# A change to a kernel

A Trainium2 kernel in raw Bass for eight cores. Each change is traced through the code before it is run; then its result is given, and at the end why.

## The inputs

From the reference program:

~~~python
kernel_name = 'mk_prb_d1_jaxref_1024_f81179'
def setup_inputs(seed: int = 0):
    np.random.seed(seed)
    _w = jnp.asarray
    def _L0_attn_setup():
        import jax, jax.numpy as jnp
        import numpy as np
        H = 16
        EPS = 1e-12
        def _l2norm(t):
            n = jnp.sqrt(jnp.sum(t * t, axis=-1, keepdims=True))
            return t / jnp.maximum(n, EPS)
        key = jax.random.key(seed)
        ks = jax.random.split(key, 7)
        B, L, D = (2, 2048, 1024)
        s = 0.02
        return {'x': jax.random.normal(ks[0], (B, L, D), dtype=jnp.float32), 'Wq': jax.random.normal(ks[1], (D, D), dtype=jnp.float32) * s, 'Wk': jax.random.normal(ks[2], (D, D), dtype=jnp.float32) * s, 'Wv': jax.random.normal(ks[3], (D, D), dtype=jnp.float32) * s, 'Wo': jax.random.normal(ks[4], (D, D), dtype=jnp.float32) * s, 'Wb': jax.random.normal(ks[5], (D, H), dtype=jnp.float32) * s, 'bb': jnp.zeros((H,), dtype=jnp.float32)}
    _L0_attn_in = _L0_attn_setup()
    def _L0_ffn_setup():
        import jax, jax.numpy as jnp
        import numpy as np
        MAX_VAL = 100.0
        key = jax.random.key(seed)
        k1, k2, k3 = jax.random.split(key, 3)
        B, S, D_IN, D_OUT = (4, 8192, 1024, 1024)
        x = jax.random.normal(k1, (B, S, D_IN), dtype=jnp.float32)
        weights = jax.random.normal(k2, (D_OUT, D_IN), dtype=jnp.float32)
        scale = jnp.ones((D_OUT,), dtype=jnp.float32)
        bias = jax.random.normal(k3, (D_OUT,), dtype=jnp.float32)
        return {'x': x, 'weights': weights, 'scale': scale, 'bias': bias}
    _L0_ffn_in = _L0_ffn_setup()
    _d = {
        "L0_attn_x": _L0_attn_in["x"],
        "L0_attn_Wq": _L0_attn_in["Wq"],
        "L0_attn_Wk": _L0_attn_in["Wk"],
        "L0_attn_Wv": _L0_attn_in["Wv"],
        "L0_attn_Wo": _L0_attn_in["Wo"],
        "L0_attn_Wb": _L0_attn_in["Wb"],
        "L0_attn_bb": _L0_attn_in["bb"],
        "L0_ffn_weights": _L0_ffn_in["weights"],
        "L0_ffn_scale": _L0_ffn_in["scale"],
        "L0_ffn_bias": _L0_ffn_in["bias"],
    }
    _x0 = _d["L0_attn_x"]
    _d["L0_attn_x"] = jax.random.normal(jax.random.fold_in(jax.random.key(seed), 1), (16, 2048, 1024), dtype=_x0.dtype)
    del _x0
    return _d
~~~

## The kernel

This version passes the check below. Parts that the changes do not touch are left out, as marked.

~~~python
import numpy as np
import concourse.bass as bass
import concourse.mybir as mybir
from concourse.bass_utils import run_bass_kernel_spmd
F32 = mybir.dt.float32
BF16 = mybir.dt.bfloat16
AF = mybir.ActivationFunctionType
ALU = mybir.AluOpType
AX = mybir.AxisListType
D = 1024
H = 16
DH = 64
NT = D // 128
PAIRS = H // 2
TL = 128
LN_EPS = 1e-5
L2_EPS = 1e-12
CLIP = 100.0
LEAD = 4
XS = 4
XNS = 2
XTS = 5
KS = 5
QS = 4
OS = 6
CS = 2
def mixed(t):
    if t <= LEAD:
        return []
    if t < LEAD + 4:
        u = t - LEAD - 1
        return [2 * u, 2 * u + 1]
    return [t - 2]
def bank_tables(ntl):
    number, bank_of, before, latest = {}, {}, {}, {}
    def add(key, bank, name, count):
        number[key] = len(number)
        bank_of[key] = bank
        before[key] = latest.get(bank)
        latest[bank] = (name, count)
    def first(kind, name, t):
        for j in range(2):
            add((kind, t, j), 2 * t + j, name, 2 * t + j + 1)
    rot = [0]
    def turn(key, name, count):
        add(key, rot[0] % 7, name, count)
        rot[0] += 1
    def pair(kind, name, t):
        for j in range(2):
            turn((kind, t, j), name, 2 * t + j + 1)
    add(("x", 0), 4, "x_turned", 1)
    add(("x", 1), 5, "x_turned", 2)
    add(("f", 0), 4, "scale_ev", 1)
    add(("f", 1), 5, "scale_ev", 2)
# ... lines 55 to 69 left out
    def score(t):
        for i in range(4):
            turn(("s", t, i), "masked", 4 * t + i + 1)
    def context(t):
        for half in range(2):
            turn(("c", t, half), "ctx_ev", 2 * t + half + 1)
    last = ntl - 1
    turn(("b", LEAD), "z_done", 2)
    pair("k", "kh_done", LEAD)
    pair("q", "qh_done", LEAD)
    turn(("v", LEAD, 0), "v_ev", 2 * LEAD + 1)
    turn(("b", LEAD + 1), "z_done", 3)
    turn(("v", LEAD, 1), "v_ev", 2 * LEAD + 2)
    score(0)
    pair("y", "y_ev", LEAD)
    for t in range(LEAD + 1, last):
        a = mixed(t)[-1]
        early = t < LEAD + 4
        s = a if early else t - 1
        score(s)
        context(s - 1)
        pair("k", "kh_done", t)
        pair("q", "qh_done", t)
        turn(("b", t + 1), "z_done", t + 1 - LEAD + 2)
        if early:
            pair("w", "w_add", s - 1)
        pair("v", "v_ev", t)
# ... lines 97 to 100 left out
        pair("w", "w_add", a)
    score(last - 1)
    context(last - 2)
    pair("k", "kh_done", last)
    pair("q", "qh_done", last)
    pair("v", "v_ev", last)
    pair("w", "w_add", last - 2)
# ... lines 108 to 116 left out
def build_program(NB=2, L=2048):
    CH = L // TL
    NTL = NB * CH
    LAST = NTL - 1
    nc = bass.Bass("TRN2", target_bir_lowering=False)
    x_hbm = nc.dram_tensor("x", [NB * L, D], F32, kind="ExternalInput").ap()
    wq_hbm = nc.dram_tensor("wq", [D, D], F32, kind="ExternalInput").ap()
    wk_hbm = nc.dram_tensor("wk", [D, D], F32, kind="ExternalInput").ap()
    wv_hbm = nc.dram_tensor("wv", [D, D], F32, kind="ExternalInput").ap()
    wo_hbm = nc.dram_tensor("wo", [D, D], F32, kind="ExternalInput").ap()
    wb_hbm = nc.dram_tensor("wb", [128, NT * H], F32, kind="ExternalInput").ap()
    bb_hbm = nc.dram_tensor("bb", [1, H], F32, kind="ExternalInput").ap()
    wfT_hbm = nc.dram_tensor("wfT", [D, D], F32, kind="ExternalInput").ap()
    fsc_hbm = nc.dram_tensor("fsc", [1, D], F32, kind="ExternalInput").ap()
    fbi_hbm = nc.dram_tensor("fbi", [1, D], F32, kind="ExternalInput").ap()
    out_hbm = nc.dram_tensor("out", [NB * L, D], F32, kind="ExternalOutput").ap()
    Wq = nc.alloc_sbuf_tensor("Wq", [128, NT * D], BF16)
    Wk = nc.alloc_sbuf_tensor("Wk", [128, NT * D], BF16)
    Wv = nc.alloc_sbuf_tensor("Wv", [128, NT * D], BF16)
    Wo = nc.alloc_sbuf_tensor("Wo", [128, NT * D], BF16)
    Wf = nc.alloc_sbuf_tensor("Wf", [128, NT * D], BF16)
    Wb = nc.alloc_sbuf_tensor("Wb", [128, NT * H], BF16)
    bb = nc.alloc_sbuf_tensor("bb_all", [128, H], F32)
    bias = nc.alloc_sbuf_tensor("bias_all", [128, D], F32)
    scale = nc.alloc_sbuf_tensor("scale_all", [128, D], BF16)
    ident = nc.alloc_sbuf_tensor("ident", [128, TL], BF16)
    mask = nc.alloc_sbuf_tensor("mask", [128, TL], BF16)
    iota = nc.alloc_sbuf_tensor("iota", [128, TL], F32)
    eps = nc.alloc_sbuf_tensor("eps", [128, 1], F32)
    xf = nc.alloc_sbuf_tensor("xf", [128, XS * D], F32)
    xn = nc.alloc_sbuf_tensor("xn", [128, XNS * D], BF16)
    xnT = nc.alloc_sbuf_tensor("xnT", [128, XTS * D], BF16)
    kh = nc.alloc_sbuf_tensor("kh", [128, KS * D], BF16)
    kT = nc.alloc_sbuf_tensor("kT", [128, KS * D], BF16)
    qh = nc.alloc_sbuf_tensor("qh", [128, QS * D], BF16)
    qT = nc.alloc_sbuf_tensor("qT", [128, KS * D], BF16)
    vt = nc.alloc_sbuf_tensor("vt", [128, KS * D], BF16)
    sT = nc.alloc_sbuf_tensor("sT", [128, 2 * D], BF16)
    ctxT = nc.alloc_sbuf_tensor("ctxT", [128, CS * D], BF16)
    Sb = nc.alloc_sbuf_tensor("Sb", [128, 2 * 512], BF16)
    outt = nc.alloc_sbuf_tensor("outt", [128, OS * D], F32)
    sq = nc.alloc_sbuf_tensor("sq", [128, 2 * 512], F32)
    bn = nc.alloc_sbuf_tensor("bn", [128, 12], F32)
    mv = nc.alloc_sbuf_tensor("mv", [128, 4 * 2], F32)
    lnv = nc.alloc_sbuf_tensor("lnv", [128, 4], F32)
    rstd = nc.alloc_sbuf_tensor("rstd", [128, 4], F32)
    nmr = nc.alloc_sbuf_tensor("nmr", [128, 4], F32)
    zb = nc.alloc_sbuf_tensor("zb", [128, LEAD * H], F32)
    ez = nc.alloc_sbuf_tensor("ez", [128, LEAD * H], F32)
    lz = nc.alloc_sbuf_tensor("lz", [128, LEAD * H], F32)
    beta = nc.alloc_sbuf_tensor("beta", [128, LEAD * H], F32)
    ssk = nc.alloc_sbuf_tensor("ssk", [128, 2 * H], F32)
    lnk = nc.alloc_sbuf_tensor("lnk", [128, 2 * H], F32)
    rk = nc.alloc_sbuf_tensor("rk", [128, 2 * H], F32)
    fk = nc.alloc_sbuf_tensor("fk", [128, 2 * H], F32)
    ssq = nc.alloc_sbuf_tensor("ssq", [128, 2 * H], F32)
    lnq = nc.alloc_sbuf_tensor("lnq", [128, 2 * H], F32)
    rq = nc.alloc_sbuf_tensor("rq", [128, 2 * H], F32)
    pS = nc.alloc_psum_tensor("pS", [128, 512], F32)
    pB = [nc.alloc_psum_tensor(f"pB{i}", [128, 512], F32) for i in range(7)]
    banks = [p[:, :] for p in pB] + [pS[:, :]]
    fill, bank_of, before = bank_tables(NTL)
    def new_sem(name):
        return nc.alloc_semaphore(name=name)
# ... lines 181 to 184 left out
    wk_landed = [new_sem(f"wk_landed{i}") for i in range(NT)]
    wq_landed = [new_sem(f"wq_landed{i}") for i in range(NT)]
    wv_landed = [new_sem(f"wv_landed{i}") for i in range(NT)]
    wo_landed = [new_sem(f"wo_landed{i}") for i in range(NT)]
    wf_landed = [new_sem(f"wf_landed{i}") for i in range(NT)]
    wb_landed = new_sem("wb_landed")
    bb_landed = new_sem("bb_landed")
    bias_row_landed = new_sem("bias_row_landed")
    scale_row_landed = new_sem("scale_row_landed")
    bias_parts = new_sem("bias_parts")
    x_added = [new_sem(f"x_added{i}") for i in range(OS)]
    stored = [new_sem(f"stored{i}") for i in range(OS)]
    bank_full = new_sem("bank_full")
# ... lines 198 to 206 left out
    guard_k = new_sem("guard_k")
# ... lines 208 to 217 left out
    sq_done = new_sem("sq_done")
# ... lines 219 to 221 left out
    frees = {n: new_sem(n) for n in ("x_turned", "z_done", "kh_done", "qh_done", "v_ev", "y_ev", "w_add", "scale_ev", "bias_ev",
                                      "masked", "ctx_ev")}
# ... lines 224 to 227 left out
    def slot(buf, t, n, c0=0, c1=D):
        return buf[:, (t % n) * D + c0:(t % n) * D + c1]
    def turns(t, n, first=0):
        return 16 * len(range(first + (t - first) % n, t + 1, n))
    def bank(key):
        return banks[bank_of[key]]
    def beta_count(t):
        return 1 if t < LEAD else t - LEAD + 2
    def last_in_batch(t):
        return t % CH == CH - 1
    def pe_program(pe):
        def claim(key):
            if before[key] is not None:
                name, count = before[key]
                pe.wait_ge(frees[name], count)
            return bank(key)
        def xnT_ready(t):
            if t < LEAD:
                pe.wait_ge(frees["x_turned"], t + 1)
            else:
                pe.wait_ge(xnT_landed[t % XTS], turns(t, XTS, LEAD))
        def turn_x(t):
            pe.wait_ge(affine, t + 1)
            dst = bank(("x", t)).bitcast(BF16)
            for i in range(NT):
                ins = pe.transpose(dst[:, i * 128:i * 128 + 128], slot(xn, t, XNS, i * 128, i * 128 + 128),
                                   ident[:, :])
            ins.then_inc(bank_full, 1)
        def slices(kind, W, tiles, there=None):
# ... lines 257 to 271 left out
        def spread_scale():
            pe.wait_ge(ident_done, 2)
            pe.wait_ge(scale_row_landed, 16)
            for j in range(2):
                pe.matmul(claim(("f", j)), ones_row, scale_row[:, j * 512:j * 512 + 512],
                          start=True, stop=True).then_inc(bank_full, 1)
        def spread_bias(j):
            pe.wait_ge(bias_parts, 5)
            b = claim(("g", j))
            for i in range(3):
                ins = pe.matmul(b, ones_row, bias_row[i][:, j * 512:j * 512 + 512], start=(i == 0), stop=(i == 2))
            ins.then_inc(bank_full, 1)
        def value_slice(di):
            if di == 3:
                spread_scale()
            if di >= 4 and di - 2 < LEAD:
                turn_x(di - 2)
            if di >= 6:
                spread_bias(di - 6)
            pe.wait_ge(wv_landed[di], 16)
        def ffn_slice(di):
            pe.wait_ge(sign_done, di + 1)
        def key_slice(di):
            pe.wait_ge(wk_landed[di], 16)
        def first_keys():
            for lo, hi in ((0, 5), (5, NT)):
                for t in range(2):
                    for di in range(lo, hi):
                        if t == 0:
                            key_slice(di)
                        for j in range(2):
                            key = ("k", t, j)
                            if di == 0:
                                claim(key)
                            ins = pe.matmul(bank(key), slot(xnT, t, XTS, di * 128, di * 128 + 128),
                                            Wk[:, di * D + j * 512:di * D + j * 512 + 512],
                                            start=(di == 0), stop=(di == NT - 1))
                            if di == NT - 1:
                                ins.then_inc(bank_full, 1)
        def query_slice(di):
            pe.wait_ge(wq_landed[di], 16)
        def first_betas():
            b = claim(("b", 0))
            pe.wait_ge(wb_landed, 16)
            for t in range(LEAD):
                for di in range(NT):
                    ins = pe.matmul(b[:, t * H:(t + 1) * H], slot(xnT, t, XTS, di * 128, di * 128 + 128),
                                    Wb[:, di * H:(di + 1) * H], start=(di == 0), stop=(di == NT - 1))
            ins.then_inc(bank_full, 1)
        def beta_logits(t):
            b = claim(("b", t))
            xnT_ready(t)
            for di in range(NT):
                ins = pe.matmul(b[:, 0:H], slot(xnT, t, XTS, di * 128, di * 128 + 128),
                                Wb[:, di * H:(di + 1) * H], start=(di == 0), stop=(di == NT - 1))
            ins.then_inc(bank_full, 1)
        def project(kind, W, t, j, ahead=None, at=2):
            b = claim((kind, t, j))
            for di in range(NT):
                if di == at and ahead is not None:
                    group_ready(*ahead)
                if di == 6 and ahead is not None:
                    queries_turned(ahead[0])
                ins = pe.matmul(b, slot(xnT, t, XTS, di * 128, di * 128 + 128),
                                W[:, di * D + j * 512:di * D + j * 512 + 512],
                                start=(di == 0), stop=(di == NT - 1))
            ins.then_inc(bank_full, 1)
        def mix_half(t, j, ahead=None):
            b = claim(("w", t, j))
            for c in range(PAIRS):
                p = 2 * (c % 4) + c // 4
                if c == 2 and ahead is not None:
                    group_ready(*ahead)
                if c == 6 and ahead is not None:
                    queries_turned(ahead[0])
                if j == 0 and c % 4 == 0:
                    pe.wait_ge(frees["ctx_ev"], 2 * t + c // 4 + 1)
                if t == 0 and j == 0:
                    pe.wait_ge(wo_landed[p], 16)
                ins = pe.matmul(b, slot(ctxT, t, CS, c * 128, c * 128 + 128),
                                Wo[:, p * D + j * 512:p * D + j * 512 + 512],
                                start=(c == 0), stop=(c == PAIRS - 1))
            ins.then_inc(bank_full, 1)
        def mix(t, ahead=None):
            mix_half(t, 0)
            mix_half(t, 1, ahead)
# ... lines 358 to 371 left out
        def queries_turned(s):
            if s is not None:
                pe.wait_ge(qT_landed[s % KS], turns(s, KS))
        def scores(t):
            for half in range(2):
                into = [bank(("s", t, 2 * half)), bank(("s", t, 2 * half + 1))]
                for i in range(4):
                    c0 = (t % KS) * D + (4 * half + i) * 128
                    for h01 in range(2):
                        rows = slice(64 * h01, 64 * h01 + 64)
                        for k01 in range(2):
                            ins = pe.matmul(into[h01][64 * k01:64 * k01 + 64, i * 128:(i + 1) * 128],
                                            kT[rows, c0 + 64 * k01:c0 + 64 * k01 + 64], qT[rows, c0:c0 + 128],
                                            start=True, stop=True)
                        if i == 3:
                            ins.then_inc(bank_full, 1)
        def context(t):
            first = t % CH == 0
            into = [bank(("c", t, 0)), claim(("c", t, 1))]
            if not first:
                for i in range(4):
                    for half in range(2):
                        p = 2 * i + half
                        for h01 in range(2):
                            head = slice(64 * h01, 64 * h01 + 64)
                            rows = slice(64 * (h01 ^ half), 64 * (h01 ^ half) + 64)
                            s0 = ((t - 1) % 2) * 512 + p * 64
                            c0 = (t % KS) * D + p * 128
                            pe.matmul(into[half][rows, i * 128:(i + 1) * 128], Sb[head, s0:s0 + 64],
                                      qT[head, c0:c0 + 128], start=(i == 0), stop=True, skip_group_check=True)
            for half in range(2):
                for i in range(4):
                    p = 2 * i + half
                    for h01 in range(2):
                        rows = slice(64 * (h01 ^ half), 64 * (h01 ^ half) + 64)
                        v0 = (t % KS) * D + p * 128 + 64 * h01
                        s0 = (p // 4) * D + h01 * 512 + (p % 4) * 128
                        ins = pe.matmul(into[half][rows, i * 128:(i + 1) * 128], vt[:, v0:v0 + 64],
                                        sT[:, s0:s0 + 128], start=(first and i == 0), stop=True, skip_group_check=True)
                ins.then_inc(bank_full, 1)
            if last_in_batch(t):
                return
            for p in range(PAIRS):
                for h01 in range(2):
                    rows = slice(64 * h01, 64 * h01 + 64)
                    c0 = (t % KS) * D + p * 128 + 64 * h01
                    ins = pe.matmul(pS[rows, 64 * p:64 * p + 64], kh[:, c0:c0 + 64], vt[:, c0:c0 + 64],
                                    start=False, stop=True, skip_group_check=True)
            ins.then_inc(state_full, 1)
# ... lines 421 to 439 left out
            project("q", Wq, t, 0)
            project("q", Wq, t, 1)
        t = LEAD
        beta_logits(t)
        project("k", Wk, t, 0)
        project("k", Wk, t, 1)
        project("q", Wq, t, 0)
        project("q", Wq, t, 1)
        project("v", Wv, t, 0)
        beta_logits(t + 1)
        project("v", Wv, t, 1, (0, None), at=6)
        scores(0)
        project("y", Wf, t, 0)
        project("y", Wf, t, 1, (1, 0))
        for t in range(LEAD + 1, LEAD + 4):
            u, a = mixed(t)
            scores(a)
            context(u)
            project("k", Wk, t, 0)
            project("k", Wk, t, 1)
            project("q", Wq, t, 0)
            project("q", Wq, t, 1)
            beta_logits(t + 1)
            mix(u)
            project("v", Wv, t, 0)
            project("v", Wv, t, 1, (a + 1, a))
# ... lines 466 to 470 left out
        for t in range(LEAD + 4, LAST):
            scores(t - 1)
            context(t - 2)
            project("k", Wk, t, 0)
            project("k", Wk, t, 1)
            project("q", Wq, t, 0)
            project("q", Wq, t, 1)
            beta_logits(t + 1)
            project("v", Wv, t, 0)
            project("v", Wv, t, 1)
            project("y", Wf, t, 0)
            project("y", Wf, t, 1)
            mix(t - 2, (t, t - 1))
        scores(LAST - 1)
        context(LAST - 2)
        project("k", Wk, LAST, 0)
        project("k", Wk, LAST, 1)
        project("q", Wq, LAST, 0)
        project("q", Wq, LAST, 1)
        project("v", Wv, LAST, 0)
# ... lines 491 to 500 left out
    def act_program(act):
        steps = [0]
        def settle(ins):
            steps[0] += 1
            ins.then_inc(act_step, 1)
            act.wait_ge(act_step, steps[0])
        def rstd_of(t):
            c = t % 4
            act.wait_ge(stats_done, t + 1)
            settle(act.activation(lnv[:, c:c + 1], mv[:, 2 * c + 1:2 * c + 2], AF.Ln, bias=eps[:, :]))
            act.activation(rstd[:, c:c + 1], lnv[:, c:c + 1], AF.Exp, scale=-0.5).then_inc(rstd_done, 1)
        def normalise(t):
            c = t % 4
            act.wait_ge(nmr_done, t - LEAD + 1)
            u = t - XNS
            if u < LEAD:
                act.wait_ge(bank_full, fill[("x", u)] + 1)
            else:
                act.wait_ge(xnT_landed[u % XTS], turns(u, XTS, LEAD))
            act.activation(slot(xn, t, XNS), slot(xf, t, XS), AF.Identity,
                           bias=nmr[:, c:c + 1], scale=rstd[:, c:c + 1]).then_inc(affine, 1)
        def xnT_evac(t):
            act.wait_ge(bank_full, fill[("x", t)] + 1)
            act.copy(slot(xnT, t, XTS), bank(("x", t)).bitcast(BF16)).then_inc(frees["x_turned"], 1)
        def beta_of(t, c0, c1):
            act.wait_ge(frees["z_done"], beta_count(t))
            settle(act.activation(ez[:, c0:c1], zb[:, c0:c1], AF.Exp, scale=-1.0))
            settle(act.activation(lz[:, c0:c1], ez[:, c0:c1], AF.Ln, bias=1.0))
            act.activation(beta[:, c0:c1], lz[:, c0:c1], AF.Exp, scale=-1.0).then_inc(beta_done, 1)
        def square(key, n):
            act.wait_ge(bank_full, fill[key] + 1)
            if n >= 2:
                act.wait_ge(sum_done, n - 1)
            act.activation(sq[:, (n % 2) * 512:(n % 2 + 1) * 512], bank(key), AF.Square).then_inc(sq_done, 1)
        def rk_of(t):
            c = slice((t % 2) * H, (t % 2 + 1) * H)
            act.wait_ge(guard_k, t + 1)
            settle(act.activation(lnk[:, c], ssk[:, c], AF.Ln))
            act.activation(rk[:, c], lnk[:, c], AF.Exp, scale=-0.5).then_inc(rk_done, 1)
        def rq_of(t):
            c = slice((t % 2) * H, (t % 2 + 1) * H)
            act.wait_ge(guard_q, t + 1)
            settle(act.activation(lnq[:, c], ssq[:, c], AF.Ln))
            act.activation(rq[:, c], lnq[:, c], AF.Exp, scale=-0.5).then_inc(rq_done, 1)
        def v_evac(t, j):
            key = ("v", t, j)
            act.wait_ge(bank_full, fill[key] + 1)
            act.copy(slot(vt, t, KS, j * 512, j * 512 + 512), bank(key)).then_inc(frees["v_ev"], 1)
        def ctx_evac(t, half):
            key = ("c", t, half)
            act.wait_ge(bank_full, fill[key] + 1)
            act.copy(slot(ctxT, t, CS, half * 512, half * 512 + 512), bank(key)).then_inc(frees["ctx_ev"], 1)
        def spad_evac(t):
            if last_in_batch(t):
                return
            act.wait_ge(state_full, t - t // CH + 1)
            act.copy(Sb[:, (t % 2) * 512:(t % 2 + 1) * 512], pS[:, :]).then_inc(spad_ev, 1)
# ... lines 558 to 587 left out
            n += 2
            rq_of(t)
        t = LEAD
        square(("k", t, 0), n)
        square(("k", t, 1), n + 1)
        beta_of(t, (t % LEAD) * H, (t % LEAD + 1) * H)
        rk_of(t)
        square(("q", t, 0), n + 2)
        square(("q", t, 1), n + 3)
        n += 4
        rq_of(t)
        v_evac(t, 0)
        v_evac(t, 1)
        beta_of(t + 1, ((t + 1) % LEAD) * H, ((t + 1) % LEAD + 1) * H)
        rstd_of(t + 2)
        normalise(t + 2)
        for t in range(LEAD + 1, NTL):
            u = mixed(t)[0]
            ctx_evac(u, 0)
            ctx_evac(u, 1)
            spad_evac(u)
            square(("k", t, 0), n)
            square(("k", t, 1), n + 1)
            rk_of(t)
            square(("q", t, 0), n + 2)
            square(("q", t, 1), n + 3)
            n += 4
            rq_of(t)
            v_evac(t, 0)
            v_evac(t, 1)
            if t + 1 < NTL:
                beta_of(t + 1, ((t + 1) % LEAD) * H, ((t + 1) % LEAD + 1) * H)
            if t + 2 < NTL:
                rstd_of(t + 2)
                normalise(t + 2)
# ... lines 623 to 630 left out
    def dve_program(v):
        def stats(t):
            c = t % 4
            v.wait_ge(x_landed[t % XS], turns(t, XS))
            if t > 0:
                v.wait_ge(stats_done, t)
            v.bn_stats(bn[:, 0:6], slot(xf, t, XS, 0, 512))
            v.bn_stats(bn[:, 6:12], slot(xf, t, XS, 512, 1024)).then_inc(bn_done, 1)
            v.wait_ge(bn_done, t + 1)
            v.bn_aggr(mv[:, 2 * c:2 * c + 2], bn[:, :]).then_inc(stats_done, 1)
        def shift(t):
            c = t % 4
            v.wait_ge(rstd_done, t + 1)
            v.wait_ge(stats_done, t + 1)
            v.tensor_scalar(nmr[:, c:c + 1], mv[:, 2 * c:2 * c + 1], -1.0, rstd[:, c:c + 1],
                            ALU.mult, ALU.mult).then_inc(nmr_done, 1)
        def first_affine(t):
            v.wait_ge(rstd_done, t + 1)
            v.wait_ge(stats_done, t + 1)
            if t >= XNS:
                v.wait_ge(bank_full, fill[("x", t - XNS)] + 1)
            v.tensor_scalar(slot(xn, t, XNS), slot(xf, t, XS), mv[:, 2 * t:2 * t + 1], rstd[:, t:t + 1],
                            ALU.subtract, ALU.mult).then_inc(affine, 1)
        def first_logits():
            v.wait_ge(bb_landed, 16)
            v.wait_ge(bank_full, fill[("b", 0)] + 1)
            v.tensor_tensor(zb[:, :].rearrange("p (a c) -> p a c", c=H),
                            bank(("b", 0))[:, 0:LEAD * H].rearrange("p (a c) -> p a c", c=H),
                            bb[:, :].unsqueeze(1).broadcast_to([128, LEAD, H]), ALU.add).then_inc(frees["z_done"], 1)
        def logits(t):
            key = ("b", t)
            c = slice((t % LEAD) * H, (t % LEAD + 1) * H)
            v.wait_ge(bank_full, fill[key] + 1)
            v.wait_ge(beta_done, beta_count(t) - 1)
            v.tensor_tensor(zb[:, c], bank(key)[:, 0:H], bb[:, :], ALU.add).then_inc(frees["z_done"], 1)
        def head_sums(ss, t, n, j):
            c0 = (t % 2) * H + j * 8
            v.wait_ge(sq_done, n + 1)
            v.tensor_reduce(ss[:, c0:c0 + 8],
                            sq[:, (n % 2) * 512:(n % 2 + 1) * 512].rearrange("p (a c) -> p a c", c=DH),
                            AX.X, ALU.add).then_inc(sum_done, 1)
        def guard(ss, t, n, sem):
            c = slice((t % 2) * H, (t % 2 + 1) * H)
            v.wait_ge(sum_done, n)
            v.tensor_scalar(ss[:, c], ss[:, c], L2_EPS * L2_EPS, None, ALU.max).then_inc(sem, 1)
        def scaled(dst, key, by, name):
            c0 = (key[1] % 2) * H + key[2] * 8
            src = bank(key).rearrange("p (a c) -> p a c", c=DH)
            v.tensor_tensor(dst.rearrange("p (a c) -> p a c", c=DH), src,
                            by[:, c0:c0 + 8].unsqueeze(2).broadcast_to([128, 8, DH]),
                            ALU.mult).then_inc(frees[name], 1)
        def key_factor(t):
            c = slice((t % 2) * H, (t % 2 + 1) * H)
            v.wait_ge(rk_done, t + 1)
            v.wait_ge(beta_done, beta_count(t))
            v.tensor_tensor(fk[:, c], rk[:, c], beta[:, (t % LEAD) * H:(t % LEAD + 1) * H],
                            ALU.mult).then_inc(fk_done, 1)
        def keys_half(t, j):
            if t >= KS:
                v.wait_ge(kT_landed[t % KS], turns(t - KS, KS))
                v.wait_ge(state_full, t - KS - (t - KS) // CH + (0 if last_in_batch(t - KS) else 1))
            v.wait_ge(fk_done, t + 1)
            scaled(slot(kh, t, KS, j * 512, j * 512 + 512), ("k", t, j), fk, "kh_done")
        def queries_half(t, j):
            v.wait_ge(rq_done, t + 1)
            if t >= QS:
                u = t - QS
                v.wait_ge(qT_landed[u % KS], turns(u, KS))
            scaled(slot(qh, t, QS, j * 512, j * 512 + 512), ("q", t, j), rq, "qh_done")
        def keys(t):
            keys_half(t, 0)
            keys_half(t, 1)
        def queries(t):
            queries_half(t, 0)
            queries_half(t, 1)
        def mask_scores(t):
            for i in range(4):
                key = ("s", t, i)
                v.wait_ge(bank_full, fill[key] + 1)
                if i == 0 and t > 0:
                    v.wait_ge(bank_full, fill[("c", t - 1, 1)] + 1)
                v.tensor_tensor(sT[:, i * 512:(i + 1) * 512].rearrange("p (a c) -> p a c", c=TL),
                                bank(key).rearrange("p (a c) -> p a c", c=TL),
                                mask[:, :].unsqueeze(1).broadcast_to([128, 4, TL]),
                                ALU.mult).then_inc(frees["masked"], 1)
        def ffn(t, j):
            key = ("y", t, j)
            o = slot(outt, t, OS, j * 512, j * 512 + 512)
            if j == 0 and t >= OS:
                v.wait_ge(stored[t % OS], turns(t - OS, OS))
            v.wait_ge(bank_full, fill[key] + 1)
            v.tensor_tensor(o, bank(key), bias[:, j * 512:j * 512 + 512], ALU.add).then_inc(frees["y_ev"], 1)
        def clip(t):
            v.wait_ge(frees["y_ev"], 2 * t + 2)
            v.tensor_scalar(slot(outt, t, OS), slot(outt, t, OS), CLIP, -CLIP, ALU.min, ALU.max).then_inc(clipped, 1)
        def mix(t):
            for j in range(2):
                key = ("w", t, j)
                o = slot(outt, t, OS, j * 512, j * 512 + 512)
                v.wait_ge(bank_full, fill[key] + 1)
                if j == 0:
                    v.wait_ge(clipped, t + 1)
                    if t >= LAST - 1:
                        v.wait_ge(x_in, t - LAST + 2)
                v.tensor_tensor(o, o, bank(key), ALU.add).then_inc(frees["w_add"], 1)
        def add_x(t):
            v.wait_ge(clipped, t + 1)
            v.tensor_tensor(slot(outt, t, OS), slot(outt, t, OS), slot(xf, t, XS), ALU.add).then_inc(x_in, 1)
        def bias_part(i):
            if i > 0:
                v.wait_ge(bias_parts, 2 * i)
            v.tensor_copy(bias_row[i], bias_rest).then_inc(bias_parts, 1)
            if i < 2:
                v.wait_ge(bias_parts, 2 * i + 1)
                v.tensor_tensor(bias_rest, bias_rest, bias_row[i], ALU.subtract).then_inc(bias_parts, 1)
        def sign(i):
            w = Wf[:, i * D:(i + 1) * D]
            v.wait_ge(wf_landed[i], 16)
            v.tensor_scalar(w, slot(outt, i, OS), 0.0, 0.5, ALU.is_ge, ALU.subtract).then_inc(compared, 1)
            v.wait_ge(compared, i + 1)
            v.tensor_tensor(w, w, scale[:, :], ALU.mult).then_inc(sign_done, 1)
# ... lines 752 to 808 left out
            queries_half(t, 0)
        queries_half(LEAD - 1, 1)
        t = LEAD
        logits(t)
        head_sums(ssk, t, n, 0)
        head_sums(ssk, t, n + 1, 1)
        guard(ssk, t, n + 2, guard_k)
        v.wait_ge(frees["qh_done"], 2 * LEAD)
        v.memset(pS[:, :], 0.0).then_inc(state_zero, 1)
        key_factor(t)
        keys_half(t, 0)
        head_sums(ssq, t, n + 2, 0)
        head_sums(ssq, t, n + 3, 1)
        n += 4
        guard(ssq, t, n, guard_q)
        keys_half(t, 1)
        queries(t)
        logits(t + 1)
        mask_scores(0)
        ffn(t, 0)
        stats(t + 2)
# ... lines 830 to 832 left out
        for t in range(LEAD + 1, NTL):
            u = mixed(t)[0]
            mask_scores(u + 1)
            if last_in_batch(u):
                v.wait_ge(bank_full, fill[("c", u, 1)] + 1)
                v.memset(pS[:, :], 0.0).then_inc(state_zero, 1)
            head_sums(ssk, t, n, 0)
            head_sums(ssk, t, n + 1, 1)
            guard(ssk, t, n + 2, guard_k)
            head_sums(ssq, t, n + 2, 0)
            key_factor(t)
            keys_half(t, 0)
            head_sums(ssq, t, n + 3, 1)
            n += 4
            guard(ssq, t, n, guard_q)
            keys_half(t, 1)
            queries(t)
            if t == LAST:
                break
            logits(t + 1)
            if t < LEAD + 4:
                mix(u)
            if t + 2 < NTL:
# ... lines 856 to 877 left out
    def pool_program(pool):
        pool.iota(iota[:, :], [[1, TL]], base=0, channel_multiplier=-1,
                  allow_small_or_imprecise_dtypes=True).then_inc(iota_done, 1)
        for i in range(NT):
            pool.dma_start(Wv[:, i * D:(i + 1) * D], wv_hbm[i * 128:(i + 1) * 128, :]).then_inc(wv_landed[i], 16)
            if i == 0:
                pool.dma_start(scale_row, fsc_hbm).then_inc(scale_row_landed, 16)
        for i in range(NT):
            if i >= OS:
                pool.wait_ge(compared, i - OS + 1)
            pool.dma_start(slot(outt, i, OS), wfT_hbm[i * 128:(i + 1) * 128, :]).then_inc(wf_landed[i], 16)
            if i == 0:
                pool.dma_start(Wb[:, :], wb_hbm).then_inc(wb_landed, 16)
        for W, hbm, landed in ((Wk, wk_hbm, wk_landed), (Wq, wq_hbm, wq_landed)):
            for i in range(NT):
                pool.dma_start(W[:, i * D:(i + 1) * D], hbm[i * 128:(i + 1) * 128, :]).then_inc(landed[i], 16)
        pool.wait_ge(qT_landed[0], 16)
        for i in range(NT):
            pool.dma_start(Wo[:, i * D:(i + 1) * D], wo_hbm[i * 128:(i + 1) * 128, :]).then_inc(wo_landed[i], 16)
        for t in range(LAST - 1):
            pool.wait_ge(frees["w_add"], 2 * t + 2)
            pool.dma_start(slot(outt, t, OS), x_hbm[t * TL:(t + 1) * TL, :],
                           accum_op=ALU.add).then_inc(x_added[t % OS], 16)
    def sp_program(sp):
        def load(t):
            if t >= XS:
                sp.wait_ge(affine, t - XS + 1)
            sp.dma_start(slot(xf, t, XS), x_hbm[t * TL:(t + 1) * TL, :]).then_inc(x_landed[t % XS], 16)
        def turn_x(t):
            sp.wait_ge(affine, t + 1)
            if t >= XTS:
                u = t - XTS
                last = ("q", u, 1) if u < LEAD else ("y", u, 1)
                sp.wait_ge(bank_full, fill[last] + 1)
            sp.dma_start_transpose(slot(xnT, t, XTS).rearrange("p (a c) -> p a c", c=TL),
                                   slot(xn, t, XNS)).then_inc(xnT_landed[t % XTS], 16)
        def turn_k(t):
            sp.wait_ge(frees["kh_done"], 2 * t + 2)
            if t >= KS:
                sp.wait_ge(bank_full, fill[("s", t - KS, 3)] + 1)
            sp.dma_start_transpose(slot(kT, t, KS).rearrange("p (a c) -> p a c", c=TL),
                                   slot(kh, t, KS)).then_inc(kT_landed[t % KS], 16)
        def turn_q(t):
            sp.wait_ge(frees["qh_done"], 2 * t + 2)
            if t >= KS:
                sp.wait_ge(bank_full, fill[("c", t - KS, 1)] + 1)
            sp.dma_start_transpose(slot(qT, t, KS).rearrange("p (a c) -> p a c", c=TL),
                                   slot(qh, t, QS)).then_inc(qT_landed[t % KS], 16)
        def store(t):
            sp.wait_ge(x_added[t % OS], turns(t, OS))
            sp.dma_start(out_hbm[t * TL:(t + 1) * TL, :], slot(outt, t, OS)).then_inc(stored[t % OS], 16)
# ... lines 929 to 975 left out
def swap_heads(w):
    return np.ascontiguousarray(w.reshape(PAIRS // 2, 2, 2, DH, D)[:, [[0, 0], [1, 1]], [[0, 1], [1, 0]]].reshape(D, D))
def beta_blocks(w):
    return np.ascontiguousarray(w.reshape(NT, 128, H).transpose(1, 0, 2).reshape(128, NT * H))
def host_layout(m):
    m = dict(m)
    m["wb"] = beta_blocks(m["wb"])
    m["wo"] = swap_heads(m["wo"])
    m["x"] = np.ascontiguousarray(m["x"].reshape(-1, D))
    m["wfT"] = np.ascontiguousarray(m.pop("wf").T)
    return m
def kernel(L0_attn_x, L0_attn_Wq, L0_attn_Wk, L0_attn_Wv, L0_attn_Wo,
           L0_attn_Wb, L0_attn_bb, L0_ffn_weights, L0_ffn_scale, L0_ffn_bias):
    B, L, D_ = L0_attn_x.shape
# ... lines 990 to 999 left out
        bb=np.ascontiguousarray(np.asarray(L0_attn_bb, dtype=np.float32).reshape(1, H)),
# ... lines 1001 to 1012 left out
~~~

## The check

Each version is built for the chip and then run in the instruction-level simulator with its race detector on. The run must end, and the outputs must be finite and agree with the reference within bounds. A version can fail by a data race, a semaphore race, a deadlock, NaN or inf, wrong values, a read of memory that it has not written, or a refusal by the build. The simulator fills memory that was never written with NaN and refuses most reads of bytes that still belong to an earlier tile.

## Change 1, to the kernel above

~~~diff
--- before.py
+++ after.py
@@ -24,6 +24,14 @@
 QS = 4
 OS = 6
 CS = 2
+KW = D + H
+KEY_HEADS = ((0, 5), (5, 10), (10, 16))
+def heads(kind, t, j):
+    if kind == "k" and t >= LEAD:
+        return KEY_HEADS[j]
+    return 8 * j, 8 * j + 8
+def keys_count(t):
+    return 2 * (min(t, LEAD - 1) + 1) + 3 * max(0, t - LEAD + 1)
 def mixed(t):
     if t <= LEAD:
         return []
@@ -48,6 +56,9 @@
     def pair(kind, name, t):
         for j in range(2):
             turn((kind, t, j), name, 2 * t + j + 1)
+    def key_banks(t):
+        for j in range(3):
+            turn(("k", t, j), "kh_done", keys_count(t) - 2 + j)
     add(("x", 0), 4, "x_turned", 1)
     add(("x", 1), 5, "x_turned", 2)
     add(("f", 0), 4, "scale_ev", 1)
@@ -74,12 +85,9 @@
         for half in range(2):
             turn(("c", t, half), "ctx_ev", 2 * t + half + 1)
     last = ntl - 1
-    turn(("b", LEAD), "z_done", 2)
-    pair("k", "kh_done", LEAD)
+    key_banks(LEAD)
     pair("q", "qh_done", LEAD)
-    turn(("v", LEAD, 0), "v_ev", 2 * LEAD + 1)
-    turn(("b", LEAD + 1), "z_done", 3)
-    turn(("v", LEAD, 1), "v_ev", 2 * LEAD + 2)
+    pair("v", "v_ev", LEAD)
     score(0)
     pair("y", "y_ev", LEAD)
     for t in range(LEAD + 1, last):
@@ -88,9 +96,8 @@
         s = a if early else t - 1
         score(s)
         context(s - 1)
-        pair("k", "kh_done", t)
+        key_banks(t)
         pair("q", "qh_done", t)
-        turn(("b", t + 1), "z_done", t + 1 - LEAD + 2)
         if early:
             pair("w", "w_add", s - 1)
         pair("v", "v_ev", t)
@@ -101,7 +108,7 @@
         pair("w", "w_add", a)
     score(last - 1)
     context(last - 2)
-    pair("k", "kh_done", last)
+    key_banks(last)
     pair("q", "qh_done", last)
     pair("v", "v_ev", last)
     pair("w", "w_add", last - 2)
@@ -131,7 +138,7 @@
     fbi_hbm = nc.dram_tensor("fbi", [1, D], F32, kind="ExternalInput").ap()
     out_hbm = nc.dram_tensor("out", [NB * L, D], F32, kind="ExternalOutput").ap()
     Wq = nc.alloc_sbuf_tensor("Wq", [128, NT * D], BF16)
-    Wk = nc.alloc_sbuf_tensor("Wk", [128, NT * D], BF16)
+    Wk = nc.alloc_sbuf_tensor("Wk", [128, NT * KW], BF16)
     Wv = nc.alloc_sbuf_tensor("Wv", [128, NT * D], BF16)
     Wo = nc.alloc_sbuf_tensor("Wo", [128, NT * D], BF16)
     Wf = nc.alloc_sbuf_tensor("Wf", [128, NT * D], BF16)
@@ -188,6 +195,7 @@
     wo_landed = [new_sem(f"wo_landed{i}") for i in range(NT)]
     wf_landed = [new_sem(f"wf_landed{i}") for i in range(NT)]
     wb_landed = new_sem("wb_landed")
+    wb_placed = new_sem("wb_placed")
     bb_landed = new_sem("bb_landed")
     bias_row_landed = new_sem("bias_row_landed")
     scale_row_landed = new_sem("scale_row_landed")
@@ -304,7 +312,7 @@
                             if di == 0:
                                 claim(key)
                             ins = pe.matmul(bank(key), slot(xnT, t, XTS, di * 128, di * 128 + 128),
-                                            Wk[:, di * D + j * 512:di * D + j * 512 + 512],
+                                            Wk[:, di * KW + j * 512:di * KW + j * 512 + 512],
                                             start=(di == 0), stop=(di == NT - 1))
                             if di == NT - 1:
                                 ins.then_inc(bank_full, 1)
@@ -318,14 +326,21 @@
                     ins = pe.matmul(b[:, t * H:(t + 1) * H], slot(xnT, t, XTS, di * 128, di * 128 + 128),
                                     Wb[:, di * H:(di + 1) * H], start=(di == 0), stop=(di == NT - 1))
             ins.then_inc(bank_full, 1)
-        def beta_logits(t):
-            b = claim(("b", t))
-            xnT_ready(t)
-            for di in range(NT):
-                ins = pe.matmul(b[:, 0:H], slot(xnT, t, XTS, di * 128, di * 128 + 128),
-                                Wb[:, di * H:(di + 1) * H], start=(di == 0), stop=(di == NT - 1))
-            ins.then_inc(bank_full, 1)
+        def keys_with_beta(t):
+            if t == LEAD:
+                pe.wait_ge(wb_placed, 1)
+            for j in range(3):
+                b = claim(("k", t, j))
+                if j == 0:
+                    xnT_ready(t)
+                c0 = KEY_HEADS[j][0] * DH
+                c1 = KEY_HEADS[j][1] * DH if j < 2 else KW
+                for di in range(NT):
+                    ins = pe.matmul(b[:, 0:c1 - c0], slot(xnT, t, XTS, di * 128, di * 128 + 128),
+                                    Wk[:, di * KW + c0:di * KW + c1], start=(di == 0), stop=(di == NT - 1))
+                ins.then_inc(bank_full, 1)
         def project(kind, W, t, j, ahead=None, at=2):
+            stride = KW if kind == "k" else D
             b = claim((kind, t, j))
             for di in range(NT):
                 if di == at and ahead is not None:
@@ -333,7 +348,7 @@
                 if di == 6 and ahead is not None:
                     queries_turned(ahead[0])
                 ins = pe.matmul(b, slot(xnT, t, XTS, di * 128, di * 128 + 128),
-                                W[:, di * D + j * 512:di * D + j * 512 + 512],
+                                W[:, di * stride + j * 512:di * stride + j * 512 + 512],
                                 start=(di == 0), stop=(di == NT - 1))
             ins.then_inc(bank_full, 1)
         def mix_half(t, j, ahead=None):
@@ -440,13 +455,10 @@
             project("q", Wq, t, 0)
             project("q", Wq, t, 1)
         t = LEAD
-        beta_logits(t)
-        project("k", Wk, t, 0)
-        project("k", Wk, t, 1)
+        keys_with_beta(t)
         project("q", Wq, t, 0)
         project("q", Wq, t, 1)
         project("v", Wv, t, 0)
-        beta_logits(t + 1)
         project("v", Wv, t, 1, (0, None), at=6)
         scores(0)
         project("y", Wf, t, 0)
@@ -455,11 +467,9 @@
             u, a = mixed(t)
             scores(a)
             context(u)
-            project("k", Wk, t, 0)
-            project("k", Wk, t, 1)
+            keys_with_beta(t)
             project("q", Wq, t, 0)
             project("q", Wq, t, 1)
-            beta_logits(t + 1)
             mix(u)
             project("v", Wv, t, 0)
             project("v", Wv, t, 1, (a + 1, a))
@@ -471,11 +481,9 @@
         for t in range(LEAD + 4, LAST):
             scores(t - 1)
             context(t - 2)
-            project("k", Wk, t, 0)
-            project("k", Wk, t, 1)
+            keys_with_beta(t)
             project("q", Wq, t, 0)
             project("q", Wq, t, 1)
-            beta_logits(t + 1)
             project("v", Wv, t, 0)
             project("v", Wv, t, 1)
             project("y", Wf, t, 0)
@@ -483,8 +491,7 @@
             mix(t - 2, (t, t - 1))
         scores(LAST - 1)
         context(LAST - 2)
-        project("k", Wk, LAST, 0)
-        project("k", Wk, LAST, 1)
+        keys_with_beta(LAST)
         project("q", Wq, LAST, 0)
         project("q", Wq, LAST, 1)
         project("v", Wv, LAST, 0)
@@ -531,7 +538,9 @@
             act.wait_ge(bank_full, fill[key] + 1)
             if n >= 2:
                 act.wait_ge(sum_done, n - 1)
-            act.activation(sq[:, (n % 2) * 512:(n % 2 + 1) * 512], bank(key), AF.Square).then_inc(sq_done, 1)
+            h0, h1 = heads(*key)
+            w = (h1 - h0) * DH
+            act.activation(sq[:, (n % 2) * 512:(n % 2) * 512 + w], bank(key)[:, 0:w], AF.Square).then_inc(sq_done, 1)
         def rk_of(t):
             c = slice((t % 2) * H, (t % 2 + 1) * H)
             act.wait_ge(guard_k, t + 1)
@@ -588,17 +597,16 @@
             n += 2
             rq_of(t)
         t = LEAD
-        square(("k", t, 0), n)
-        square(("k", t, 1), n + 1)
+        for j in range(3):
+            square(("k", t, j), n + j)
         beta_of(t, (t % LEAD) * H, (t % LEAD + 1) * H)
         rk_of(t)
-        square(("q", t, 0), n + 2)
-        square(("q", t, 1), n + 3)
-        n += 4
+        square(("q", t, 0), n + 3)
+        square(("q", t, 1), n + 4)
+        n += 5
         rq_of(t)
         v_evac(t, 0)
         v_evac(t, 1)
-        beta_of(t + 1, ((t + 1) % LEAD) * H, ((t + 1) % LEAD + 1) * H)
         rstd_of(t + 2)
         normalise(t + 2)
         for t in range(LEAD + 1, NTL):
@@ -606,17 +614,16 @@
             ctx_evac(u, 0)
             ctx_evac(u, 1)
             spad_evac(u)
-            square(("k", t, 0), n)
-            square(("k", t, 1), n + 1)
+            for j in range(3):
+                square(("k", t, j), n + j)
+            beta_of(t, (t % LEAD) * H, (t % LEAD + 1) * H)
             rk_of(t)
-            square(("q", t, 0), n + 2)
-            square(("q", t, 1), n + 3)
-            n += 4
+            square(("q", t, 0), n + 3)
+            square(("q", t, 1), n + 4)
+            n += 5
             rq_of(t)
             v_evac(t, 0)
             v_evac(t, 1)
-            if t + 1 < NTL:
-                beta_of(t + 1, ((t + 1) % LEAD) * H, ((t + 1) % LEAD + 1) * H)
             if t + 2 < NTL:
                 rstd_of(t + 2)
                 normalise(t + 2)
@@ -658,26 +665,29 @@
                             bank(("b", 0))[:, 0:LEAD * H].rearrange("p (a c) -> p a c", c=H),
                             bb[:, :].unsqueeze(1).broadcast_to([128, LEAD, H]), ALU.add).then_inc(frees["z_done"], 1)
         def logits(t):
-            key = ("b", t)
+            key = ("k", t, 2)
             c = slice((t % LEAD) * H, (t % LEAD + 1) * H)
+            w = (KEY_HEADS[2][1] - KEY_HEADS[2][0]) * DH
             v.wait_ge(bank_full, fill[key] + 1)
             v.wait_ge(beta_done, beta_count(t) - 1)
-            v.tensor_tensor(zb[:, c], bank(key)[:, 0:H], bb[:, :], ALU.add).then_inc(frees["z_done"], 1)
+            v.tensor_tensor(zb[:, c], bank(key)[:, w:w + H], bb[:, :], ALU.add).then_inc(frees["z_done"], 1)
         def head_sums(ss, t, n, j):
-            c0 = (t % 2) * H + j * 8
+            h0, h1 = heads("k" if ss is ssk else "q", t, j)
+            c0 = (t % 2) * H + h0
             v.wait_ge(sq_done, n + 1)
-            v.tensor_reduce(ss[:, c0:c0 + 8],
-                            sq[:, (n % 2) * 512:(n % 2 + 1) * 512].rearrange("p (a c) -> p a c", c=DH),
+            v.tensor_reduce(ss[:, c0:c0 + h1 - h0],
+                            sq[:, (n % 2) * 512:(n % 2) * 512 + (h1 - h0) * DH].rearrange("p (a c) -> p a c", c=DH),
                             AX.X, ALU.add).then_inc(sum_done, 1)
         def guard(ss, t, n, sem):
             c = slice((t % 2) * H, (t % 2 + 1) * H)
             v.wait_ge(sum_done, n)
             v.tensor_scalar(ss[:, c], ss[:, c], L2_EPS * L2_EPS, None, ALU.max).then_inc(sem, 1)
         def scaled(dst, key, by, name):
-            c0 = (key[1] % 2) * H + key[2] * 8
-            src = bank(key).rearrange("p (a c) -> p a c", c=DH)
+            h0, h1 = heads(*key)
+            c0 = (key[1] % 2) * H + h0
+            src = bank(key)[:, 0:(h1 - h0) * DH].rearrange("p (a c) -> p a c", c=DH)
             v.tensor_tensor(dst.rearrange("p (a c) -> p a c", c=DH), src,
-                            by[:, c0:c0 + 8].unsqueeze(2).broadcast_to([128, 8, DH]),
+                            by[:, c0:c0 + h1 - h0].unsqueeze(2).broadcast_to([128, h1 - h0, DH]),
                             ALU.mult).then_inc(frees[name], 1)
         def key_factor(t):
             c = slice((t % 2) * H, (t % 2 + 1) * H)
@@ -690,16 +700,14 @@
                 v.wait_ge(kT_landed[t % KS], turns(t - KS, KS))
                 v.wait_ge(state_full, t - KS - (t - KS) // CH + (0 if last_in_batch(t - KS) else 1))
             v.wait_ge(fk_done, t + 1)
-            scaled(slot(kh, t, KS, j * 512, j * 512 + 512), ("k", t, j), fk, "kh_done")
+            h0, h1 = heads("k", t, j)
+            scaled(slot(kh, t, KS, h0 * DH, h1 * DH), ("k", t, j), fk, "kh_done")
         def queries_half(t, j):
             v.wait_ge(rq_done, t + 1)
             if t >= QS:
                 u = t - QS
                 v.wait_ge(qT_landed[u % KS], turns(u, KS))
             scaled(slot(qh, t, QS, j * 512, j * 512 + 512), ("q", t, j), rq, "qh_done")
-        def keys(t):
-            keys_half(t, 0)
-            keys_half(t, 1)
         def queries(t):
             queries_half(t, 0)
             queries_half(t, 1)
@@ -809,21 +817,22 @@
             queries_half(t, 0)
         queries_half(LEAD - 1, 1)
         t = LEAD
-        logits(t)
         head_sums(ssk, t, n, 0)
         head_sums(ssk, t, n + 1, 1)
-        guard(ssk, t, n + 2, guard_k)
+        logits(t)
+        head_sums(ssk, t, n + 2, 2)
+        guard(ssk, t, n + 3, guard_k)
         v.wait_ge(frees["qh_done"], 2 * LEAD)
         v.memset(pS[:, :], 0.0).then_inc(state_zero, 1)
         key_factor(t)
         keys_half(t, 0)
-        head_sums(ssq, t, n + 2, 0)
-        head_sums(ssq, t, n + 3, 1)
-        n += 4
+        keys_half(t, 1)
+        head_sums(ssq, t, n + 3, 0)
+        head_sums(ssq, t, n + 4, 1)
+        n += 5
         guard(ssq, t, n, guard_q)
-        keys_half(t, 1)
+        keys_half(t, 2)
         queries(t)
-        logits(t + 1)
         mask_scores(0)
         ffn(t, 0)
         stats(t + 2)
@@ -838,18 +847,20 @@
                 v.memset(pS[:, :], 0.0).then_inc(state_zero, 1)
             head_sums(ssk, t, n, 0)
             head_sums(ssk, t, n + 1, 1)
-            guard(ssk, t, n + 2, guard_k)
-            head_sums(ssq, t, n + 2, 0)
+            logits(t)
+            head_sums(ssk, t, n + 2, 2)
+            guard(ssk, t, n + 3, guard_k)
+            head_sums(ssq, t, n + 3, 0)
             key_factor(t)
             keys_half(t, 0)
-            head_sums(ssq, t, n + 3, 1)
-            n += 4
+            keys_half(t, 1)
+            head_sums(ssq, t, n + 4, 1)
+            n += 5
             guard(ssq, t, n, guard_q)
-            keys_half(t, 1)
+            keys_half(t, 2)
             queries(t)
             if t == LAST:
                 break
-            logits(t + 1)
             if t < LEAD + 4:
                 mix(u)
             if t + 2 < NTL:
@@ -888,9 +899,13 @@
             pool.dma_start(slot(outt, i, OS), wfT_hbm[i * 128:(i + 1) * 128, :]).then_inc(wf_landed[i], 16)
             if i == 0:
                 pool.dma_start(Wb[:, :], wb_hbm).then_inc(wb_landed, 16)
-        for W, hbm, landed in ((Wk, wk_hbm, wk_landed), (Wq, wq_hbm, wq_landed)):
+        for W, hbm, landed, stride in ((Wk, wk_hbm, wk_landed, KW), (Wq, wq_hbm, wq_landed, D)):
             for i in range(NT):
-                pool.dma_start(W[:, i * D:(i + 1) * D], hbm[i * 128:(i + 1) * 128, :]).then_inc(landed[i], 16)
+                pool.dma_start(W[:, i * stride:i * stride + D],
+                               hbm[i * 128:(i + 1) * 128, :]).then_inc(landed[i], 16)
+        pool.wait_ge(wb_landed, 16)
+        pool.tensor_copy(Wk[:, :].rearrange("p (a c) -> p a c", c=KW)[:, :, D:KW],
+                         Wb[:, :].rearrange("p (a c) -> p a c", c=H)).then_inc(wb_placed, 1)
         pool.wait_ge(qT_landed[0], 16)
         for i in range(NT):
             pool.dma_start(Wo[:, i * D:(i + 1) * D], wo_hbm[i * 128:(i + 1) * 128, :]).then_inc(wo_landed[i], 16)
@@ -912,7 +927,7 @@
             sp.dma_start_transpose(slot(xnT, t, XTS).rearrange("p (a c) -> p a c", c=TL),
                                    slot(xn, t, XNS)).then_inc(xnT_landed[t % XTS], 16)
         def turn_k(t):
-            sp.wait_ge(frees["kh_done"], 2 * t + 2)
+            sp.wait_ge(frees["kh_done"], keys_count(t))
             if t >= KS:
                 sp.wait_ge(bank_full, fill[("s", t - KS, 3)] + 1)
             sp.dma_start_transpose(slot(kT, t, KS).rearrange("p (a c) -> p a c", c=TL),
~~~

### Trace

1. The diff in order.
 - `KW = D + H` = 1040, `KEY_HEADS` (5, 5 and 6 heads), `heads`, `keys_count`: new.
 - `bank_tables`: `key_banks` takes three turns for keys from tile LEAD on; the `("b", t)` turns for t >= LEAD go.
 - `Wk` grows to `NT * KW` columns; semaphore `wb_placed` is new.
 - PE: `first_keys` and `project` stride `Wk` by KW; `keys_with_beta` replaces `beta_logits` and the two later key projections.
 - ACT: `square` uses `heads`; three key squares per tile; `beta_of(t)` moves into trip t.
 - DVE: `logits` reads bank `("k", t, 2)`; sums, `scaled` and `keys_half` follow `heads`; `keys` is removed.
 - Pool: `Wk` loads use stride KW, and a `tensor_copy` places `Wb`. SP: `turn_k` waits for `keys_count(t)`.

2. Space. `Wk` adds 8 * 16 * 2 = 256 bytes per partition. The printed SBUF tensors come to: five weights 81920 before the growth; constants through `eps` 7492; `xf` to `outt` 114688; `sq` 4096; statistics and factors 2048. That is 210244, and 210500 after. The Trainium skill's SBUF page gives about 208 KiB usable, so about 2,300 bytes remain. It fits.

3. Counts of `kh_done`. Tiles 0 to 3 give 8. `keys_count(4)` = 8 + 3 = 11, and `key_banks` names 9, 10, 11. Three `scaled` calls for tile 4 supply exactly those. For LAST = 31, `keys_count` = 8 + 84 = 92, matching 28 tiles of three. `turn_k` cannot start before the last part of a tile.

4. Do PE fills match the table order? At LEAD the PE issues k (3), q (2), v (2), scores, y; the table has `key_banks`, q, v, score, y. An early trip issues scores, context, keys, q, `mix(u)`, v; the table has w before v. A steady trip has 4 + 2 + 3 + 2 + 2 + 2 + 2 = 17 turns, as before. Part of `bank_tables` is left out and not guessed. Every printed order agrees.

5. Could the rotation deadlock? Number a steady trip s 0-3, c 4-5, k 6-8, q 9-10, v 11-12, y 13-14, w 15-16. With seven banks, y0 waits for k0, y1 for k1, w0 for k2, w1 for q0, and the next s0 for q1. DVE does keys and queries before the y evacuation of that trip. None of these needs a later PE fill: `key_factor` wants `rk_done` and `beta_done`, which need only key banks, and q0 comes before v. At LEAD, score(0) lands on k0, k1, k2, q0; these are freed by `keys_half` and `queries`, ahead of `mask_scores(0)`. `group_ready` is left out and not judged. No cycle appears.

6. The two square slots. Take n as the key start. `square` with index n+2 waits for `sum_done` n+1, so k0's sum has left the slot it reuses. Index n+3 waits for n+2 (k1's sum), and n+4 for n+3 (k2's sum). DVE orders k0, k1, logits, k2, guard at n+3, then q0 at n+3 and q1 at n+4. ACT puts `rk_of(t)` before the q squares, and its guard needs only key sums. Slots and counts hold, and `n += 5` agrees on both engines.

7. Beta counts. At tile 4, `logits` waits for `beta_done` 1, supplied by the first group; its `z_done` becomes 2, which `beta_of(4)` awaits; `key_factor(4)` waits for 2. At tile 5 the numbers are 2, 3, 3. The zb slot t % 4 was last read four tiles before. Closed by `beta_count(t) - 1`.

8. Who writes the 16 extra columns of each `Wk` row? Pool waits for `wb_landed` 16, then copies to `[:, :, D:KW]`, an SBUF to SBUF copy in bf16, legal for Pool. The weight DMAs write only `i * stride:i * stride + D`, so the bytes are disjoint. PE waits for `wb_placed` at t == LEAD before the first read, having waited for all `wk_landed` in `first_keys`. `slices` is left out. Initialised.

9. Shapes. Part 2 reads columns 640 to 1040 of a row: 400 outputs, 1600 bytes, within a 2 KiB bank. Keys fill 0 to 384 and logits 384 to 400, matching `w:w + H`. Parts 0 and 1 are 320 wide, and `sq` is read only at the width that was written. `xnT_ready(t)` now precedes the first matmul of keys, with q, v and y following on PE.

10. Who reads bank `("k", t, 2)`, and in what order? ACT: `act.wait_ge(bank_full, fill[key] + 1)`, `sum_done` n+1, then Square over `bank(key)[:, 0:w]`. DVE: `logits` waits for the same `bank_full` value and for `beta_done`, then reads `bank(key)[:, w:w + H]`. Before the change logits had a bank of its own, with DVE as its sole reader.

11. Does some other wait order that pair? The DVE instruction ahead of `logits` is `head_sums(ssk, t, n + 1, 1)`, which waits for `sq_done` n+2: the squares of k0 and k1, not k2. The wait for square k2, `sq_done` n+3, belongs to `head_sums(..., n + 2, 2)`, after `logits`. In the other direction, square k2 waits for the sum of k0 only; `beta_of`, the wait on `z_done`, stands after it. Neither read is ordered against the other.

12. Do they meet in time? PE needs eight matmuls to fill k2 after k1, time in which square k1 and its sum can finish. Both engines may then be released by the very same `bank_full` increment. The two reads name disjoint columns of one bank over all 128 partitions. The Trainium skill's PSUM page states that ScalarE and VectorE on the same bank and quadrant collide, two reads and disjoint columns included. It is met at the first trip, t = 4, and again on each later tile.

13. Is the bank's later reuse safe? Its next claim waits for the third `kh_done`, which follows `logits` through `z_done`, `beta_done` and `fk_done`, and follows square k2 through the guard. Only the pair of reads is open.

14. The removed `keys` has no caller in the printed lines. Counts, slots, space and initialisation close. What stands is the unordered ACT and DVE access to the bank of key part 2, a PSUM bank conflict. Some doubt remains because both accesses are reads, which leave no wrong bytes in a checker that looks only for writes. The forecast is a race on that bank at tile 4.

Verdict before the run: it fails with a data race (chance of passing: 42 in 100).

### Result

The version failed with a data race.

~~~text
PsumBankConflict: PSUM bank conflict (core 0): Activation READ(pB2) and the earlier DVE READ(pB2) both use PSUM bank 3, partitions 0-31, and nothing orders them: the earlier instruction is DVE instruction #110 and engine Activation is only synchronized with DVE instructions through #108.
Prior Instruction I-6483 : DVE TensorTensor out=[dt.float32@zb_set:[[64, 128], [1, 16]]] in=[dt.float32@pB2_set+384:[[512, 128], [1, 16]], dt.float32@bb_all_set:[[16, 128], [1, 16]]] op=AluOpType.add  update:S[z_done]++1
Current Instruction I-8574 : ACT Activation out=[dt.float32@sq_set:[[1024, 128], [1, 384]]] in=[dt.float32@pB2_set:[[512, 128], [1, 384]], 0, 1, 0] func=ActivationFunctionType.Square  update:S[sq_done]++1
~~~

## Trying a fix

Steps 10 to 12 found this: DVE #110 is `logits(4)` reading pB2 columns 384 to 400, and ACT's Square reads columns 0 to 384. Placing `logits(t)` after the third key sum, which waits for `sq_done`, orders the pair on every tile.

~~~diff
--- before.py
+++ after.py
@@ -820,6 +820,6 @@
         head_sums(ssk, t, n, 0)
         head_sums(ssk, t, n + 1, 1)
+        head_sums(ssk, t, n + 2, 2)
         logits(t)
-        head_sums(ssk, t, n + 2, 2)
         guard(ssk, t, n + 3, guard_k)
         v.wait_ge(frees["qh_done"], 2 * LEAD)
@@ -848,6 +848,6 @@
             head_sums(ssk, t, n, 0)
             head_sums(ssk, t, n + 1, 1)
+            head_sums(ssk, t, n + 2, 2)
             logits(t)
-            head_sums(ssk, t, n + 2, 2)
             guard(ssk, t, n + 3, guard_k)
             head_sums(ssq, t, n + 3, 0)
~~~

The third sum waits for `sq_done` n+3, so DVE reads the logits only after ACT's square of part 2. No cycle arises: ACT issues that square before `beta_of(t)`, and its wait needs only k0's sum. Counts and space stay. The bank's next claim still follows both reads through `kh_done`. The left-out `group_ready` or the last trip's left-out lines could hide a second fault. Chance of passing: 85 in 100.

The patched version passed the check.

The run confirms that ordering `logits(t)` after the third key sum removes the conflict, and the check reports no second fault; the patched version was not run on a chip. The patch cures the fault and keeps the packed bank. It gives up reading the logits before k2's square and sum. A wait for `sq_done` n+3 inside `logits` would serve too, as would a `z_done` wait before ACT's square of part 2; neither was run. The forecast's doubt about `group_ready` concerned left-out lines.

## Why change 1 failed

The deciding rule is on the Trainium skill's PSUM page and is echoed by the message: two engines on one bank and quadrant at the same time collide, ScalarE and VectorE reads of disjoint columns included. In the kernel before change 1, `("b", t)` was a separate bank fill read only by DVE. Overlapping reads on a chip would raise `PSUM_COLLISION` and mostly return wrong data; this kernel's timing there is not run.

The trace in hindsight. Steps 10 and 11 hold and decided it. Recounted and right: 210500 bytes, `kh_done` 92, 17 turns, 400 columns.

The result settles step 14's doubt: the checker objects to two reads as well. Step 12's timing, both engines released together, was an estimate. Steps 4 and 5 rested partly on left-out lines of `bank_tables` and `group_ready`; the patched version changes no turn, and it passes.

To carry over. When a change packs two results into one PSUM bank so that ScalarE and VectorE each read part of it in the same 32-partition quadrant, check for a wait that orders the two reads. A shared wait on the matmul does not order them, and disjoint columns do not help.
